# A change to a kernel

A Trainium2 kernel in Tile for eight cores. Each change is traced through the code before it is run; then its result is given, and at the end why.

## The inputs

From the reference program:

~~~python
kernel_name = 'mk_conv_attn_hybrid_d2_conv_nchw512_r4_e19f9f'
~~~

The reference program's inputs, by name, type and shape, before any split over the cores:

~~~text
x: bfloat16 [16, 128, 16, 16]
L0_conv_Wq: bfloat16 [128, 128, 3, 3]
L0_conv_Wk: bfloat16 [128, 128, 3, 3]
L0_conv_Wv: bfloat16 [128, 128, 3, 3]
L0_conv_Wc: bfloat16 [128, 128, 3, 3]
L0_conv_gamma: bfloat16 [128]
L0_conv_beta: bfloat16 [128]
L1_attn_wq_s: bfloat16 [128, 128]
L1_attn_wk_s: bfloat16 [128, 128]
L1_attn_wv_r: bfloat16 [128, 32]
L1_attn_wq_r: bfloat16 [128, 128]
L1_attn_wk_ret: bfloat16 [16, 16]
L1_attn_w_out: bfloat16 [128, 128]
L1_ffn_Wg: bfloat16 [128, 8]
L1_ffn_W1: bfloat16 [8, 128, 512]
L1_ffn_W2: bfloat16 [8, 512, 128]
~~~

## The kernel

This version passes the check below.

~~~python
import numpy as np
import ml_dtypes
from contextlib import ExitStack
from concourse import mybir
import concourse.bass as bass
from concourse.libnrt import PhysicalAddress, get_dma_mask_from_physical, logical_to_physical_core_id
BF = mybir.dt.bfloat16
F32 = mybir.dt.float32
U32 = mybir.dt.uint32
ACT = mybir.ActivationFunctionType
ALU = mybir.AluOpType
AX = mybir.AxisListType
GROUPS = [list(range(8))]
COUNT = int(np.float32(128).view(np.int32))
WHY = "the core index is in range(8), so the clamped row is in range"
def input_shard_spec():
    return {}
def _consts():
    p = np.arange(128)
    ident = np.eye(128)
    center = np.eye(128) - 1.0 / 128
    ones = np.full((128, 128), 1.0 / 128)
    maskneg = np.where((p[:, None] % 8) == (p[None, :] // 16), 0.0, -1e30)
    block = ((p[:, None] // 16) == (p[None, :] // 16)).astype(np.float64)
    rep = ((p[:, None] % 16) == (p[None, :] % 16)).astype(np.float64) * (p[:, None] < 16)
    c = np.concatenate([ident, center, ones, maskneg, block, rep], axis=1).astype(ml_dtypes.bfloat16)
    nl = (p // 8) % 2
    g = [(nl == n).astype(np.float32)[:, None] / (64 * 512) * np.ones((1, 128), np.float32) for n in range(2)]
    g.append(np.tile(np.arange(8, dtype=np.float32)[None], (128, 1)))
    g.append((p % 32 == 16).astype(np.float32)[:, None])
    return c, np.ascontiguousarray(np.concatenate(g, axis=1).astype(np.float32))
def kernel(tc, ins, outs):
    nc = tc.nc
    out = outs[0]
    x = ins["x"]
    cnp, gnp = _consts()
    cten = nc.inline_tensor(cnp, name="kconst_bf")
    gten = nc.inline_tensor(gnp, name="kconst_g")
    with ExitStack() as es:
        msched = es.enter_context(ExitStack())
        msched.enter_context(tc.manual_schedule())
        sb = es.enter_context(tc.sbuf_pool(name="sb", bufs=1))
        es0 = es.enter_context(ExitStack())
        ps0 = es0.enter_context(tc.psum_pool(name="ps0", bufs=8))
        warm = sb.tile([128, 512], BF, name="warm")
        nc.vector.memset(warm[:].bitcast(U32), 0)
        pid = nc.sync.partition_id()
        pidv = nc.vector.partition_id()
        pidp = nc.gpsimd.partition_id()
        def psP(shape, dt=F32):
            return ps0.tile(shape, dt, name="psP", tag="P", bufs=8)
        cst = sb.tile([128, 6, 128], BF, name="cst")
        xl = sb.tile([128, 16, 4, 16], BF, name="xl")
        wn = [sb.tile([128, 128, 9], BF, name=f"wn{i}") for i in range(4)]
        G = sb.tile([128, 265], F32, name="G")
        wsrc = [ins[w].rearrange("o i a b -> o (i a b)") for w in ("L0_conv_Wq", "L0_conv_Wk", "L0_conv_Wv", "L0_conv_Wc")]
        def wload(eng, i):
            eng.dma_start(out=wn[i][:].rearrange("p a b -> p (a b)"), in_=wsrc[i])
        nc.scalar.dma_start(out=cst[:].rearrange("p a b -> p (a b)")[:, 0:128], in_=cten[:, 0:128])
        wload(nc.scalar, 0)
        nc.scalar.preload_act_table_set("natural_log_exp_and_others")
        start = nc.s_assert_within(nc.sync.snap(2 * pid - 1 + (pid == 0) - (pid == 7)), 0, 12, skip_runtime_bounds_check_because=WHY)
        nc.sync.dma_start(out=xl[:], in_=x.rearrange("n c h w -> c n h w")[:, :, bass.ds(start, 4), :])
        wload(nc.sync, 1)
        wload(nc.sync, 2)
        nc.sync.dma_start(out=cst[:].rearrange("p a b -> p (a b)")[:, 128:768], in_=cten[:, 128:768])
        wqs = sb.tile([128, 8, 16], BF, name="wqs")
        wks = sb.tile([128, 8, 16], BF, name="wks")
        nc.sync.dma_start(out=wqs[:].rearrange("p a b -> p (a b)"), in_=ins["L1_attn_wq_s"][:, :])
        nc.sync.dma_start(out=wks[:].rearrange("p a b -> p (a b)"), in_=ins["L1_attn_wk_s"][:, :])
        wload(nc.sync, 3)
        xo = sb.tile([128, 2, 256], BF, name="xo")
        nc.sync.dma_start(out=xo[:], in_=x.rearrange("n c h w -> c n (h w)")[:, bass.ds(2 * pid, 2), :])
        wqr = sb.tile([128, 128], BF, name="wqr")
        wvr = sb.tile([128, 32], BF, name="wvr")
        wout = sb.tile([128, 128], BF, name="wout")
        wkr = sb.tile([16, 16], BF, name="wkr")
        gb = sb.tile([128, 2], BF, name="gb")
        wg = sb.tile([128, 8], BF, name="wg")
        pn = sb.tile([128, 16, 6, 18], BF, name="pn")
        pv = sb.tile([128, 6, 18, 16], BF, name="pv")
        nc.vector.memset(pn[:].rearrange("p a b c -> p (a b c)").bitcast(U32), 0)
        nc.gpsimd.memset(pv[:].rearrange("p a b c -> p (a b c)").bitcast(U32), 0)
        eps5 = sb.tile([128, 1], F32, name="eps5")
        nc.vector.memset(eps5[:], 1e-5)
        nhalf = sb.tile([128, 2], F32, name="nhalf")
        nc.vector.memset(nhalf[:], -0.5)
        rv = nc.s_assert_within(nc.vector.snap(1 + (pidv == 0) - (pidv == 7)), 0, 2, skip_runtime_bounds_check_because=WHY)
        rp = nc.s_assert_within(nc.gpsimd.snap(1 + (pidp == 0) - (pidp == 7)), 0, 2, skip_runtime_bounds_check_because=WHY)
        imk = [[sb.tile([128, 18, 16], BF, name=f"im{b}{k}") for k in range(3)] for b in range(2)]
        ev = sb.tile([128, 16, 256], BF, name="ev")
        wqp = sb.tile([128, 8, 32], BF, name="wqp")
        wkp = sb.tile([128, 8, 32], BF, name="wkp")
        rva = [sb.tile([128, 2, 33], BF, name=f"rva{b}") for b in range(2)]
        wcat = sb.tile([128, 160], BF, name="wcat")
        nc.gpsimd.dma_start(out=wqr[:], in_=ins["L1_attn_wq_r"][:, :])
        nc.gpsimd.dma_start(out=wkr[:], in_=ins["L1_attn_wk_ret"][:, :])
        nc.gpsimd.dma_start(out=wvr[:], in_=ins["L1_attn_wv_r"][:, :])
        nc.gpsimd.dma_start(out=G[:], in_=gten[:, :])
        for b in range(2):
            for k in range(3):
                nc.gpsimd.memset(imk[b][k][:].rearrange("p b c -> p (b c)").bitcast(U32), 0)
        nc.gpsimd.tensor_copy(pv[:, bass.ds(rp, 4), 1:17, :], xl[:].rearrange("c n r w -> c r w n"))
        nc.scalar.dma_start(out=gb[:, 0:1], in_=ins["L0_conv_gamma"].rearrange("(p o) -> p o", o=1))
        nc.scalar.dma_start(out=gb[:, 1:2], in_=ins["L0_conv_beta"].rearrange("(p o) -> p o", o=1))
        nc.sync.dma_start(out=wout[:], in_=ins["L1_attn_w_out"][:, :])
        nc.sync.dma_start(out=wg[:], in_=ins["L1_ffn_Wg"][:, :])
        w1 = sb.tile([128, 8, 512], BF, name="w1")
        w2 = sb.tile([128, 8, 4, 128], BF, name="w2")
        for q in range(2):
            s = slice(4 * q, 4 * q + 4)
            nc.sync.dma_start(out=w1[:, s, :], in_=ins["L1_ffn_W1"].rearrange("e d f -> d e f")[:, s, :])
            nc.sync.dma_start(out=w2[:, s, :, :], in_=ins["L1_ffn_W2"].rearrange("e (p k) d -> p e k d", k=4)[:, s, :, :])
        nc.gpsimd.memset(wqp[:].rearrange("p a b -> p (a b)").bitcast(U32), 0)
        nc.gpsimd.memset(wkp[:].rearrange("p a b -> p (a b)").bitcast(U32), 0)
        for b in range(2):
            nc.gpsimd.memset(rva[b][:], 1.0)
        nc.gpsimd.tensor_copy(wcat[:, 128:144], wvr[:, 16:32])
        nc.gpsimd.tensor_tensor(wcat[:, 144:160], wvr[:, 0:16], wvr[:, 16:32], ALU.subtract)
        nc.gpsimd.tensor_copy(wqp[:, :, 0:16], wqs[:])
        nc.gpsimd.tensor_copy(wkp[:, :, 0:16], wks[:])
        nc.gpsimd.memset(ev[:].rearrange("p a b -> p (a b)").bitcast(U32), 0)
        gbf = sb.tile([128, 2], F32, name="gbf")
        nc.gpsimd.tensor_copy(gbf[:], gb[:])
        bmf = sb.tile([128, 128], F32, name="bmf")
        nc.gpsimd.tensor_copy(bmf[:], cst[:, 4, :])
        ones16 = G[:, 264:265]
        nm = sb.tile([128, 2, 4, 32], BF, name="nm")
        nc.gpsimd.memset(nm[:].rearrange("p a b c -> p (a b c)").bitcast(U32), 0)
        ident = cst[:, 0, :]
        cent = cst[:, 1, :]
        onesm = cst[:, 2, :]
        mneg = cst[:, 3, :]
        bmask = cst[:, 4, :]
        rep = cst[0:16, 5, :]
        iota = G[:, 256:264]
        wpd = psP([128, 512])
        def dummy(n, m=512, pd=wpd):
            for _ in range(n):
                nc.tensor.matmul(pd[:, 0:m], warm[:, 0:128], warm[:, 0:m], start=True, stop=True)
        wt = [[sb.tile([128, 5 - z, 128], BF, name=f"wt{i}{z}") for z in range(2)] for i in range(4)]
        def tap(w, t):
            return w[t // 5][:, t % 5, :]
        def wtrans_pe(i):
            pts = [psP([128, 5 - z, 128], BF) for z in range(2)]
            for t in range(9):
                nc.tensor.transpose(pts[t // 5][:, t % 5, :], wn[i][:, :, t], ident)
            return pts
        gk = sb.tile([128, 2, 128], BF, name="gk")
        gp = sb.tile([128, 2, 128], BF, name="gp")
        gr = sb.tile([128, 128], F32, name="gr")
        gs = sb.tile([128, 1], F32, name="gs")
        gl = sb.tile([1, 128], F32, name="gl")
        gc = sb.tile([1, 1], F32, name="gc")
        def gram():
            pg = psP([128, 2, 128])
            for z, w in enumerate((wqs, wks)):
                nc.tensor.matmul(pg[:, z, :], w[:].rearrange("p a b -> p (a b)"), w[:].rearrange("p a b -> p (a b)"), start=True, stop=True)
            nc.vector.tensor_tensor(gk[:], pg[:], bmask.unsqueeze(1).to_broadcast([128, 2, 128]), ALU.mult)
        def conv_qk(i):
            p = psP([128, 16, 2, 16])
            for t in range(9):
                if i == 1 and t == 5:
                    gram()
                kh, kw = t // 3, t % 3
                nc.tensor.matmul(p[:], tap(wt[i], t), pn[:, :, 1 + kh:3 + kh, kw:kw + 16], start=(t == 0), stop=(t == 8))
            return p[:].rearrange("c n r w -> c n (r w)")
        dummy(6)
        pt0 = wtrans_pe(0)
        nc.scalar.copy(wt[0][0][:], pt0[0][:])
        nc.vector.tensor_copy(wt[0][1][:], pt0[1][:])
        nc.vector.tensor_copy(pn[:, :, bass.ds(rv, 4), 1:17], xl[:])
        dummy(3)
        pq = conv_qk(0)
        pt1 = wtrans_pe(1)
        nc.scalar.copy(wt[1][0][:], pt1[0][:])
        nc.vector.tensor_copy(wt[1][1][:], pt1[1][:])
        pt2 = wtrans_pe(2)
        q_ = sb.tile([128, 4, 128], BF, name="q_")
        nc.scalar.activation(q_[:].rearrange("c a (n x) -> c a n x", x=8), pq.rearrange("c n (a x) -> c a n x", x=8), ACT.Copy, scale=float(1.0 / np.sqrt(128.0)))
        pk = conv_qk(1)
        nc.vector.tensor_copy(wt[2][1][:], pt2[1][:])
        nc.scalar.copy(wt[2][0][:], pt2[0][:])
        pg2 = psP([128, 2, 128])
        for z in range(2):
            nc.tensor.matmul(pg2[:, z, :], gk[:, z, :], gk[:, 1 - z, :], start=True, stop=True)
        nc.vector.tensor_copy(gp[:], pg2[:])
        k_ = sb.tile([128, 4, 128], BF, name="k_")
        nc.scalar.copy(k_[:].rearrange("c a (x n) -> c (a x) n", x=8), pk.rearrange("c n w -> c w n"))
        pvt = [psP([128, 2, 128]) for _ in range(2)]
        def conv_v(a):
            r, h = a // 2, a % 2
            for t in range(9):
                kh, kw = t // 3, t % 3
                nc.tensor.matmul(pvt[r][:, h, :], pv[:, 1 + r + kh, kw + 8 * h:kw + 8 * h + 8, :].rearrange("c w n -> c (w n)"), tap(wt[2], t), start=(t == 0), stop=(t == 8))
        conv_v(0)
        pS = [psP([128, 2, 128]) for _ in range(2)]
        for a in range(4):
            nc.tensor.matmul(pS[a // 2][:, a % 2, :], ident, mneg, start=True, stop=False)
            nc.tensor.matmul(pS[a // 2][:, a % 2, :], q_[:, a, :], k_[:, a, :], start=False, stop=True)
        conv_v(1)
        conv_v(2)
        pg3 = psP([128, 2, 128])
        for z in range(2):
            nc.tensor.matmul(pg3[:, z, :], gp[:, 1 - z, :], gp[:, z, :], start=True, stop=True)
        conv_v(3)
        nmax = [sb.tile([128, 2], F32, name=f"nmax{r}") for r in range(2)]
        E = [sb.tile([128, 2, 128], BF, name=f"E{r}") for r in range(2)]
        ssum = [sb.tile([128, 2], F32, name=f"ssum{r}") for r in range(2)]
        rs = [sb.tile([128, 2], F32, name=f"rs{r}") for r in range(2)]
        vt = [sb.tile([128, 2, 128], BF, name=f"vt{r}") for r in range(2)]
        ET = [sb.tile([128, 2, 128], BF, name=f"ET{r}") for r in range(2)]
        a2a = sb.tile([128, 4, 128], BF, name="a2a")
        for r in range(2):
            nc.vector.tensor_reduce(nmax[r][:], pS[r][:], AX.X, ALU.max, negate=True)
        for r in range(2):
            for h in range(2):
                nc.scalar.activation(E[r][:, h, :], pS[r][:, h, :], ACT.Exp, bias=nmax[r][:, h:h + 1], accum_out=ssum[r][:, h:h + 1])
        nc.vector.tensor_copy(vt[0][:], pvt[0][:])
        gq = sb.tile([128, 128], F32, name="gq")
        nc.vector.tensor_copy(gq[:], pg3[:, 1])
        nc.vector.scalar_tensor_tensor(gr[:], pg3[:, 0], 1.0, gq[:], ALU.mult, ALU.mult, accum_out=gs[:])
        nc.vector.tensor_copy(vt[1][:], pvt[1][:])
        pK = psP([128, 16])
        nc.tensor.matmul(pK[:], rep, wkr[:], start=True, stop=True)
        pE = [psP([128, 2, 128], BF) for _ in range(2)]
        pV = [psP([128, 2, 128]) for _ in range(2)]
        for r in range(2):
            for h in range(2):
                nc.tensor.transpose(pE[r][:, h, :], E[r][:, h, :], ident)
        pg4 = psP([1, 128])
        nc.tensor.matmul(pg4[:], gs[:], bmf[:], start=True, stop=True)
        nc.vector.tensor_copy(ET[0][:], pE[0][:])
        nc.scalar.copy(ET[1][:], pE[1][:])
        for r in range(2):
            nc.vector.reciprocal(rs[r][:], ssum[r][:])
            for h in range(2):
                nc.tensor.matmul(pV[r][:, h, :], ET[r][:, h, :], vt[r][:, h, :], start=True, stop=True)
        nc.vector.tensor_tensor(a2a[:, 0:2], pV[0][:], rs[0][:].unsqueeze(2).to_broadcast([128, 2, 128]), ALU.mult)
        for h in range(2):
            nc.scalar.activation(a2a[:, 2 + h, :], pV[1][:, h, :], ACT.Copy, scale=rs[1][:, h:h + 1])
        y = sb.tile([128, 512], BF, name="y")
        with tc.collective(replica_groups=GROUPS, shared_outs=[y[:]], sems=1) as cc:
            (rsem,) = cc.sems
            inc = cc.remote_dma_broadcast_einops(y[:], a2a[:].rearrange("p a b -> p (a b)"), remote_sem=rsem, rearrange="R (S a) f -> S (R a) f")
            cc.wait_inc(rsem, inc, acquire=[y[:]])
        cc = es.enter_context(tc.collective(replica_groups=GROUPS, shared_outs=[ev[:]], sems=3))
        nc.vector.tensor_scalar(gl[:], pg4[:], 200.0, 0.0, ALU.is_lt, ALU.add, accum_out=gc[:])
        wkb = sb.tile([128, 8, 16], BF, name="wkb")
        nc.vector.tensor_tensor(wkb[:], bmask.rearrange("p (a b) -> p a b", a=8), pK[:].unsqueeze(1).to_broadcast([128, 8, 16]), ALU.mult)
        pt3 = wtrans_pe(3)
        nc.scalar.copy(wt[3][0][:], pt3[0][:])
        nc.scalar.copy(wt[3][1][:], pt3[1][:])
        pW = psP([128, 2, 128], BF)
        nc.tensor.transpose(pW[:, 0, :], wkb[:].rearrange("p a b -> p (a b)"), ident)
        nc.tensor.transpose(pW[:, 1, :], wqr[:], ident)
        wTT = sb.tile([128, 2, 128], BF, name="wTT")
        nc.vector.tensor_copy(wTT[:], pW[:])
        pU = psP([128, 128])
        nc.tensor.matmul(pU[:], wTT[:, 1, :], wTT[:, 0, :], start=True, stop=True)
        nc.scalar.copy(wcat[:, 0:128], pU[:])
        safe = nc.values_load(gc[0:1, 0:1].bitcast(mybir.dt.int32), min_val=0, max_val=COUNT, skip_runtime_bounds_check_because="it counts 128 comparisons")
        es0.close()
        msched.close()
        def rest(exact, es):
            msched = es.enter_context(ExitStack())
            msched.enter_context(tc.manual_schedule())
            sb = es.enter_context(tc.sbuf_pool(name="sb1", bufs=1))
            wk = es.enter_context(tc.sbuf_pool(name="wk", bufs=2))
            ps = es.enter_context(tc.psum_pool(name="ps", bufs=2, reuse_waits="tile"))
            def psA(shape, dt=F32):
                return ps.tile(shape, dt, name="psA", tag="A", bufs=2)
            def psC(shape, dt=F32):
                return ps.tile(shape, dt, name="psC", tag="C", bufs=4)
            e2 = sb.tile([128, 2], F32, name="e2")
            pT = psC([128, 2, 8, 2, 2, 8], BF)
            pdm = psC([128, 512])
            dummy(3, pd=pdm)
            ysq = sb.tile([128, 512], BF, name="ysq")
            nc.vector.tensor_reduce(e2[:, 0:1], y[:], AX.X, ALU.add)
            nc.scalar.activation(ysq[:], y[:], ACT.Square, accum_out=e2[:, 1:2])
            for a in range(4):
                nc.tensor.transpose(pT[:, :, :, a // 2, a % 2, :].rearrange("c n R x -> c R n x"), y[:, a * 128:(a + 1) * 128], ident)
            pG = psC([128, 2, 2])
            dummy(2, pd=pdm)
            for n in range(2):
                nc.tensor.matmul(pG[:, n, :], G[:, n * 128:(n + 1) * 128], e2[:], start=True, stop=True)
            dummy(6, pd=pdm)
            mm = sb.tile([128, 2, 2], F32, name="mm")
            nc.vector.tensor_copy(mm[:], pG[:])
            var = sb.tile([128, 2], F32, name="var")
            for n in range(2):
                nc.vector.scalar_tensor_tensor(var[:, n:n + 1], mm[:, n, 0:1], mm[:, n, 0:1], mm[:, n, 1:2], ALU.mult, ALU.subtract)
            rstd = sb.tile([128, 2], F32, name="rstd")
            nc.scalar.activation(rstd[:], var[:], ACT.Ln, bias=eps5[:], scale=-1.0)
            nc.scalar.activation(rstd[:], rstd[:], ACT.Exp, scale=-0.5)
            z_ = [sb.tile([128, 16, 16], F32, name=f"z{n}") for n in range(2)]
            nc.vector.tensor_scalar(z_[0][:].rearrange("c a b -> c (a b)"), pT[:, 0].rearrange("c R r h x -> c (R r h x)"), mm[:, 0, 0:1], None, ALU.subtract)
            sc = sb.tile([128, 2], F32, name="sc")
            nc.vector.tensor_scalar(sc[:], rstd[:], gbf[:, 0:1], None, ALU.mult)
            nc.vector.tensor_scalar(z_[1][:].rearrange("c a b -> c (a b)"), pT[:, 1].rearrange("c R r h x -> c (R r h x)"), mm[:, 1, 0:1], None, ALU.subtract)
            for n in range(2):
                nc.scalar.activation(imk[n][1][:, 1:17, :], z_[n][:], ACT.Relu, bias=gbf[:, 1:2], scale=sc[:, n:n + 1])
                nc.vector.tensor_copy(imk[n][0][:, 1:17, 1:16], imk[n][1][:, 1:17, 0:15])
                nc.vector.tensor_copy(imk[n][2][:, 1:17, 0:15], imk[n][1][:, 1:17, 1:16])
            t1 = [sb.tile([128, 128], F32, name=f"t1{v}") for v in range(4)]
            mv1 = [sb.tile([128, 2, 2], F32, name=f"mv1{b}") for b in range(2)]
            rst1 = [sb.tile([128, 2], F32, name=f"rst1{b}") for b in range(2)]
            nmr = [sb.tile([128, 1], F32, name=f"nmr{b}") for b in range(2)]
            xt1 = [sb.tile([128, 128], BF, name=f"xt1{v}") for v in range(4)]
            xn1 = [sb.tile([128, 256], BF, name=f"xn1{b}") for b in range(2)]
            sqt = [[sb.tile([128, 2, 128], BF, name=f"sq{b}{i}") for i in range(2)] for b in range(2)]
            skt = [sb.tile([128, 2, 256], BF, name=f"sk{b}") for b in range(2)]
            u = [sb.tile([128, 2, 8, 16], F32, name=f"u{b}") for b in range(2)]
            X = {}
            def xconv(v):
                b, i = v // 2, v % 2
                X[v] = (psA if b == 0 else psC)([128, 128])
                nc.tensor.matmul(X[v][:], xo[:, b, 128 * i:128 * i + 128], ident, start=True, stop=False)
                for n, t in enumerate((1, 4, 7, 0, 3, 6, 2, 5, 8)):
                    kh, kw = t // 3, t % 3
                    nc.tensor.matmul(X[v][:], imk[b][kw][:, kh + 8 * i:kh + 8 * i + 8, :].rearrange("c h w -> c (h w)"), tap(wt[3], t), start=False, stop=(n == 8))
            def stats1(v):
                b, i = v // 2, v % 2
                st = wk.tile([128, 6], F32, name="st1")
                nc.vector.bn_stats(st[:], X[v][:])
                nc.vector.bn_aggr(mv1[b][:, i, :], st[:])
            def rsqrt1(b):
                nc.scalar.activation(rst1[b][:], mv1[b][:, :, 1], ACT.Ln, bias=eps5[:])
                nc.scalar.activation(rst1[b][:], rst1[b][:], ACT.Exp, scale=-0.5)
            def norm1(b):
                nc.vector.scalar_tensor_tensor(nmr[b][:], mv1[b][:, 1, 0:1], -1.0, rst1[b][:, 1:2], ALU.mult, ALU.mult)
                nc.vector.tensor_scalar(xt1[2 * b][:], X[2 * b][:], mv1[b][:, 0, 0:1], rst1[b][:, 0:1], ALU.subtract, ALU.mult)
                nc.scalar.activation(xt1[2 * b + 1][:], X[2 * b + 1][:], ACT.Identity, bias=nmr[b][:], scale=rst1[b][:, 1:2])
            def trans1(b):
                p = psC([128, 2, 128], BF)
                for i in range(2):
                    nc.tensor.transpose(p[:, i], xt1[2 * b + i][:], ident)
                nc.vector.tensor_copy(xn1[b][:], p[:].rearrange("c a b -> c (a b)"))
            def keep1(v):
                nc.scalar.copy(t1[v][:], X[v][:])
            def qk_pe(b):
                pq, pk = psC([128, 2, 256]), psC([128, 2, 256])
                for w, p in ((wkp, pk), (wqp, pq)):
                    for g in range(2):
                        nc.tensor.matmul(p[:, g], w[:, 4 * g:4 * g + 4, :].rearrange("p a b -> p (a b)"), xn1[b][:], start=True, stop=True)
                return pq, pk
            def q_ev(b, i, pq, act):
                if act:
                    nc.scalar.activation(sqt[b][i][:], pq[:, :, i * 128:(i + 1) * 128], ACT.Copy, scale=0.25)
                else:
                    nc.vector.tensor_scalar(sqt[b][i][:], pq[:, :, i * 128:(i + 1) * 128], 0.25, None, ALU.mult)
            def k_ev(b, pk):
                nc.vector.tensor_copy(skt[b][:], pk[:])
            def guard(b):
                if exact:
                    nc.vector.tensor_scalar(skt[b][:], skt[b][:], ones16, None, ALU.add)
                    for i in range(2):
                        for g in range(2):
                            pm = psA([128, 4, 256])
                            for h in range(4):
                                o = 32 * h
                                nc.tensor.matmul(pm[:, h, :], sqt[b][i][o:o + 16, g, :], skt[b][o:o + 16, g, :], start=True, stop=True)
                            nc.vector.tensor_reduce(nm[:, g, :, 16], pm[:], AX.X, ALU.max, negate=True)
                        pn_ = psA([128, 2, 128], BF)
                        for g in range(2):
                            nc.tensor.transpose(pn_[:, g, :], nm[:, g].rearrange("p a b -> p (a b)"), ident)
                        nc.vector.tensor_tensor(sqt[b][i][:], sqt[b][i][:], pn_[:], ALU.add)
            def u_pe(b):
                p = psC([128, 2, 256])
                for k in range(2):
                    nc.tensor.matmul(p[:, k, 0:160], xn1[b][:, k * 128:(k + 1) * 128], wcat[:], start=True, stop=True)
                return p
            def u_ev(b, p):
                nc.vector.tensor_copy(rva[b][:, :, 0:32], p[:, :, 128:160])
                nc.vector.tensor_copy(u[b][:].rearrange("p a b c -> p a (b c)"), p[:, :, 0:128])
            Es, Rs = {}, {}
            T = [{} for _ in range(4)]
            def sim(v, p):
                b, i = v // 2, v % 2
                pa = psA([128, 2, 2, 2, 128])
                for g in range(2):
                    for j in range(2):
                        for k in range(2):
                            o = 64 * p + 32 * k
                            nc.tensor.matmul(pa[:, k, g, j, :], skt[b][o:o + 32, g, j * 128:(j + 1) * 128], sqt[b][i][o:o + 32, g, :], start=True, stop=True)
                Ea = wk.tile([128, 2, 2, 2, 128], BF, name="Ea", bufs=4)
                nc.scalar.activation(Ea[:], pa[:], ACT.Exp)
                Es[v, p] = Ea
            def retr(v, p):
                b = v // 2
                if p == 0:
                    Rs[v] = psC([128, 8, 33])
                for g in range(2):
                    for k in range(2):
                        h = 4 * g + 2 * p + k
                        for j in range(2):
                            nc.tensor.matmul(Rs[v][:, h, :], Es[v, p][:, k, g, j, :], rva[b][:, j, :], start=(j == 0), stop=(j == 1))
            def tail_a(v):
                R = Rs[v]
                pr = wk.tile([128, 8, 16], F32, name="pr")
                rsm = wk.tile([128, 8], F32, name="rsm", bufs=3)
                dd = wk.tile([128, 8], F32, name="dd", bufs=3)
                nc.vector.tensor_tensor(pr[:], R[:, :, 16:32], u[v // 2][:, v % 2], ALU.mult)
                nc.vector.reciprocal(rsm[:], R[:, :, 32])
                nc.vector.tensor_reduce(dd[:], pr[:], AX.X, ALU.add)
                if v < 2:
                    nc.vector.scalar_tensor_tensor(dd[:], dd[:], -0.25, rsm[:], ALU.mult, ALU.mult)
                    nc.vector.tensor_scalar(dd[:], dd[:], 80.0, None, ALU.min)
                else:
                    nc.vector.tensor_tensor(dd[:], dd[:], rsm[:], ALU.mult)
                o2 = wk.tile([128, 8, 16], F32, name="o2", bufs=3)
                nc.vector.tensor_tensor(o2[:], R[:, :, 0:16], rsm[:].unsqueeze(2).to_broadcast([128, 8, 16]), ALU.mult)
                T[v].update(rsm=rsm, dd=dd, o2=o2)
            def tail_act(v):
                th = wk.tile([128, 8], F32, name="th")
                if v < 2:
                    nc.scalar.activation(th[:], T[v]["dd"][:], ACT.Exp)
                else:
                    nc.scalar.activation(th[:], T[v]["dd"][:], ACT.Tanh, scale=0.125)
                T[v]["th"] = th
            def tail_b(v):
                R, th, rsm = Rs[v], T[v]["th"], T[v]["rsm"]
                w0 = wk.tile([128, 8], F32, name="w0")
                if v < 2:
                    nc.vector.tensor_scalar(th[:], th[:], 1.0, None, ALU.add)
                    nc.vector.reciprocal(th[:], th[:])
                    nc.vector.tensor_tensor(w0[:], th[:], rsm[:], ALU.mult)
                else:
                    nc.vector.tensor_scalar(th[:], th[:], 0.5, 0.5, ALU.mult, ALU.add)
                    nc.vector.tensor_tensor(w0[:], th[:], rsm[:], ALU.mult)
                o1 = wk.tile([128, 8, 16], F32, name="o1")
                nc.vector.tensor_tensor(o1[:], R[:, :, 16:32], w0[:].unsqueeze(2).to_broadcast([128, 8, 16]), ALU.mult)
                ob = wk.tile([128, 128], BF, name="ob")
                nc.vector.tensor_tensor(ob[:].rearrange("p (h c) -> p h c", h=8), o1[:], T[v]["o2"][:], ALU.add)
                T[v]["ob"] = ob
            aos, xn2, cws = {}, {}, {}
            def tail_c(v, eng=None):
                pO = psC([128, 128], BF)
                nc.tensor.transpose(pO[:], T[v]["ob"][:], ident)
                aos[v] = sb.tile([128, 128], BF, name=f"ao{v}")
                (eng or nc.vector.tensor_copy)(aos[v][:], pO[:])
            t2 = [sb.tile([128, 128], F32, name=f"t2{v}") for v in range(4)]
            def tail_e(v):
                pX = psC([128, 128])
                st = wk.tile([128, 6], F32, name="st")
                mv = wk.tile([128, 2], F32, name="mv")
                nc.tensor.matmul(pX[:], aos[v][:], wout[:], start=True, stop=True)
                nc.vector.tensor_tensor(t2[v][:], pX[:], t1[v][:], ALU.add)
                nc.vector.bn_stats(st[:], t2[v][:])
                nc.vector.bn_aggr(mv[:], st[:])
                rst = wk.tile([128, 1], F32, name="rst2")
                nc.vector.tensor_scalar(rst[:], mv[:, 1:2], 1e-5, None, ALU.add)
                nc.gpsimd.tensor_tensor(rst[:], rst[:], nhalf[:, 0:1], ALU.pow)
                T[v].update(mv=mv, rst=rst)
            def tail_f(v):
                xt = wk.tile([128, 128], BF, name="xt")
                nc.vector.tensor_scalar(xt[:], t2[v][:], T[v]["mv"][:, 0:1], T[v]["rst"][:], ALU.subtract, ALU.mult)
                T[v]["xt"] = xt
            def tail_g(v, eng=None):
                pXT = psC([128, 128], BF)
                nc.tensor.transpose(pXT[:], T[v]["xt"][:], ident)
                xn2[v] = sb.tile([128, 128], BF, name=f"xn2{v}")
                (eng or nc.vector.tensor_copy)(xn2[v][:], pXT[:])
            def router_a(v):
                pL = psC([128, 8])
                nc.tensor.matmul(pL[:], xn2[v][:], wg[:], start=True, stop=True)
                L = wk.tile([128, 8], F32, name="L")
                nc.vector.tensor_copy(L[:], pL[:])
                srt = wk.tile([128, 8], F32, name="srt")
                idx = wk.tile([128, 8], U32, name="idx")
                nc.vector.max(srt[:], L[:])
                d12 = wk.tile([128, 1], F32, name="d12")
                nc.vector.tensor_tensor(d12[:], srt[:, 0:1], srt[:, 1:2], ALU.subtract)
                nc.vector.max_index(idx[:], srt[:], L[:])
                idf = wk.tile([128, 8], F32, name="idf")
                (nc.vector if v == 0 else nc.gpsimd).tensor_copy(idf[:], idx[:])
                T[v].update(d12=d12, idf=idf)
            def router_act(v):
                tw = wk.tile([128, 1], F32, name="tw")
                nc.scalar.activation(tw[:], T[v]["d12"][:], ACT.Tanh, scale=0.5)
                T[v]["tw"] = tw
            def router_b(v):
                eng = nc.vector if v == 0 else nc.gpsimd
                tw, idf = T[v]["tw"], T[v]["idf"]
                w12 = wk.tile([128, 2], F32, name="w12")
                eng.tensor_scalar(w12[:, 0:1], tw[:], 0.5, 0.5, ALU.mult, ALU.add)
                eng.tensor_scalar(w12[:, 1:2], tw[:], -0.5, 0.5, ALU.mult, ALU.add)
                c8 = wk.tile([128, 2, 8], F32, name="c8")
                for z in range(2):
                    eng.tensor_scalar(c8[:, z], iota, idf[:, z:z + 1], w12[:, z:z + 1], ALU.is_equal, ALU.mult)
                cws[v] = sb.tile([128, 8], F32, name=f"cw{v}")
                eng.tensor_tensor(cws[v][:], c8[:, 0], c8[:, 1], ALU.add)
            hs_, po_ = {}, {}
            acc = [[sb.tile([128, 128], F32, name=f"acc{v}{z}") for z in range(2)] for v in range(4)]
            accb = [sb.tile([128, 128], BF, name=f"accb{v}") for v in range(4)]
            t3 = [sb.tile([128, 256], BF, name=f"t3{b}") for b in range(2)]
            outv = out.rearrange("n c h w -> c n (h w)")
            def up(s):
                v, e0 = s // 4, 2 * (s % 4)
                pa = psA([128, 2, 4, 128])
                for e in range(2):
                    for f in range(4):
                        nc.tensor.matmul(pa[:, e, f, :], w1[:, e0 + e, :].rearrange("p (a k) -> p k a", k=4)[:, f, :], xn2[v][:], start=True, stop=True)
                hs = wk.tile([128, 2, 4, 128], BF, name="hs", bufs=3)
                nc.scalar.activation(hs[:], pa[:], ACT.Silu)
                hs_[s] = hs
            def down(s):
                v, e0 = s // 4, 2 * (s % 4)
                po = psC([128, 2, 128])
                for e in range(2):
                    for f in range(4):
                        nc.tensor.matmul(po[:, e, :], hs_[s][:, e, f, :], w2[:, e0 + e, f, :], start=(f == 0), stop=(f == 3))
                po_[s] = po
            def comb(s):
                v, e0 = s // 4, 2 * (s % 4)
                for e in range(2):
                    c = cws[v][:, e0 + e:e0 + e + 1]
                    if e0 == 0 and e == 1:
                        nc.vector.tensor_scalar(acc[v][1][:], po_[s][:, e], c, None, ALU.mult)
                    else:
                        prev = t2[v] if e0 == 0 else acc[v][e]
                        nc.vector.scalar_tensor_tensor(acc[v][e][:], po_[s][:, e], c, prev[:], ALU.mult, ALU.add)
            def finish(v):
                b, ks = v // 2, slice(128 * (v % 2), 128 * (v % 2) + 128)
                (nc.vector if v == 3 else nc.gpsimd).tensor_tensor(accb[v][:], acc[v][0][:], acc[v][1][:], ALU.add)
                pF = psC([128, 128], BF)
                nc.tensor.transpose(pF[:], accb[v][:], ident)
                nc.vector.tensor_copy(t3[b][:, ks], pF[:])
            def gather(z):
                b = 0 if z == 0 else 1
                ks = (slice(0, 256), slice(0, 128), slice(128, 256))[z]
                evb = ev[:].rearrange("p (m b) f -> p b m f", b=2)[:, b]
                rsem = cc.sems[z]
                for arm in tc.SwitchCoreId(engines=[mybir.EngineType.Pool], n=128):
                    me = arm.logical % 8
                    base = arm.logical - me
                    tgt = PhysicalAddress.from_phys(logical_to_physical_core_id(base), arm.pa.node_id)
                    if me != 0:
                        mask = get_dma_mask_from_physical(arm.pa.phys, tgt.phys)
                        cc.remote_dma(ev[:, 2 * me + b, ks], t3[b][:, ks], remote_sem=rsem, pid=tgt.pnc, routing_id=tgt.rid, dma_engine_mask=mask)
                    else:
                        tot = 0
                        for m in range(1, 8):
                            tot += bin(get_dma_mask_from_physical(logical_to_physical_core_id(base + m), tgt.phys)).count("1")
                        if z == 0:
                            cc.wait_entry_barrier(synchronizes=[ev[:]])
                        cc.wait_inc(rsem, tot, acquire=[evb[:, :, ks]])
                if z != 1:
                    ov = outv.rearrange("c (m b) f -> c b m f", b=2)[:, b]
                    nc.sync.dma_start(out=ov[:, 0], in_=t3[b][:])
                    nc.sync.dma_start(out=ov[:, 1:8], in_=evb[:, 1:8])
            msched.close()
            msched.enter_context(tc.manual_schedule(engines={mybir.EngineType.Activation, mybir.EngineType.SP}))
            for v in range(4):
                xconv(v)
            stats1(0)
            stats1(1)
            rsqrt1(0)
            norm1(0)
            stats1(2)
            stats1(3)
            trans1(0)
            keep1(0)
            keep1(1)
            rsqrt1(1)
            qk0 = qk_pe(0)
            k_ev(0, qk0[1])
            q_ev(0, 0, qk0[0], True)
            q_ev(0, 1, qk0[0], True)
            guard(0)
            norm1(1)
            sim(0, 0)
            pu0 = u_pe(0)
            sim(0, 1)
            trans1(1)
            u_ev(0, pu0)
            keep1(2)
            keep1(3)
            qk1 = qk_pe(1)
            k_ev(1, qk1[1])
            q_ev(1, 0, qk1[0], False)
            q_ev(1, 1, qk1[0], False)
            guard(1)
            sim(1, 0)
            retr(0, 0)
            sim(1, 1)
            retr(0, 1)
            pu1 = u_pe(1)
            tail_a(0)
            u_ev(1, pu1)
            tail_act(0)
            sim(2, 0)
            retr(1, 0)
            tail_b(0)
            sim(2, 1)
            retr(1, 1)
            tail_a(1)
            sim(3, 0)
            retr(2, 0)
            tail_c(0)
            tail_act(1)
            sim(3, 1)
            tail_e(0)
            retr(2, 1)
            tail_b(1)
            retr(3, 0)
            tail_c(1)
            tail_f(0)
            tail_e(1)
            retr(3, 1)
            tail_g(0)
            tail_a(2)
            up(0)
            router_a(0)
            router_act(0)
            tail_act(2)
            up(1)
            tail_f(1)
            tail_g(1)
            router_b(0)
            up(2)
            tail_b(2)
            down(0)
            tail_a(3)
            tail_act(3)
            comb(0)
            up(3)
            router_a(1)
            tail_c(2, nc.scalar.copy)
            down(1)
            comb(1)
            tail_b(3)
            router_act(1)
            up(4)
            router_b(1)
            down(2)
            tail_e(2)
            comb(2)
            up(5)
            tail_c(3, nc.scalar.copy)
            tail_f(2)
            down(3)
            comb(3)
            tail_e(3)
            up(6)
            tail_g(2)
            finish(0)
            down(4)
            comb(4)
            tail_f(3)
            up(7)
            router_a(2)
            tail_g(3)
            down(5)
            comb(5)
            router_act(2)
            up(8)
            router_b(2)
            router_a(3)
            down(6)
            comb(6)
            router_act(3)
            up(9)
            router_b(3)
            down(7)
            comb(7)
            up(10)
            finish(1)
            gather(0)
            down(8)
            comb(8)
            for s in range(11, 16):
                up(s)
                down(s - 2)
                comb(s - 2)
                if s == 14:
                    finish(2)
                    gather(1)
            down(14)
            comb(14)
            down(15)
            comb(15)
            finish(3)
            gather(2)
        with tc.If(safe >= COUNT) as branch:
            with ExitStack() as arm:
                rest(False, arm)
        with branch.Else():
            with ExitStack() as arm:
                rest(True, arm)
~~~

## The check

Each version is built for the chip and then run in the instruction-level simulator with its race detector on. The run must end, and the outputs must be finite and agree with the reference within bounds. A version can fail by a data race, a semaphore race, a deadlock, NaN or inf, wrong values, a read of memory that it has not written, or a refusal by the build. The simulator fills memory that was never written with NaN and refuses most reads of bytes that still belong to an earlier tile. Tile gives a tile its slot at its first write; tiles of one tag take their slots in the order in which the code first writes them, while other ready work may be reordered; a deadlock over slots is found when the kernel is built.

## Change 1, to the kernel above

~~~diff
--- before.py
+++ after.py
@@ -245,7 +245,7 @@
             inc = cc.remote_dma_broadcast_einops(y[:], a2a[:].rearrange("p a b -> p (a b)"), remote_sem=rsem, rearrange="R (S a) f -> S (R a) f")
             cc.wait_inc(rsem, inc, acquire=[y[:]])
         cc = es.enter_context(tc.collective(replica_groups=GROUPS, shared_outs=[ev[:]], sems=3))
-        nc.vector.tensor_scalar(gl[:], pg4[:], 200.0, 0.0, ALU.is_lt, ALU.add, accum_out=gc[:])
+        nc.vector.tensor_scalar(gl[:], pg4[:], 0.001, 0.0, ALU.is_lt, ALU.add, accum_out=gc[:])
         wkb = sb.tile([128, 8, 16], BF, name="wkb")
         nc.vector.tensor_tensor(wkb[:], bmask.rearrange("p (a b) -> p a b", a=8), pK[:].unsqueeze(1).to_broadcast([128, 8, 16]), ALU.mult)
         pt3 = wtrans_pe(3)
~~~

### Trace

1. The diff has one hunk. In `nc.vector.tensor_scalar(gl[:], pg4[:], 0.001, 0.0, ALU.is_lt, ALU.add, accum_out=gc[:])` the immediate falls from 200.0 to 0.001. It touches `gl` [1,128], `pg4` (PSUM, [1,128]) and `gc` [1,1]; no shape, tag or semaphore changes.

2. What does `gc` feed? `safe = nc.values_load(gc[0:1, 0:1].bitcast(...))` and `tc.If(safe >= COUNT)`. COUNT is the bit pattern of 128.0. Positive floats order like their bits, so the fast arm needs all 128 comparisons true. A count of 0 to 128 stays within min_val 0 and max_val COUNT. That closes the load.

3. What is compared? `gk` holds per-head Grams Gq and Gk. `gp` holds GqGk and GkGq, and `pg3` holds their squares. The `gs` row sums of the elementwise product, summed per 16-row block by `bmf`, give tr((GqGk)^4), the sum of the eighth powers of the singular values of Wq Wk^T. At 200 the largest is below 1.94; with normalized rows (norm squared about 128) and factor 0.25 the logits stay below about 62, safe for a bare Exp. At 0.001 every singular value must be below 0.42. Weights of scale near 1/sqrt(128) give values around 1 or more, so the Else arm, `rest(True, arm)`, is then taken. The weight scale is not printed; a scale near 0.02 would keep the fast arm.

4. Can cores disagree on the arm? The sum depends on `wqs` and `wks`, loaded whole on each core. All take one arm, and each arm issues the same `gather` calls. This closes.

5. Is the exact arithmetic right? `guard(b)` adds `ones16`, 1 at p % 32 == 16. `wkp` is zero in columns 16:32 of each head, so that row of `skt` becomes 1. The reduce writes -max to `nm[:, g, :, 16]`. Transposing [128, 4*32] puts it on row 32h+16 of `pn_`, and the add puts it into `sqt`, which was 0 there. `sim` contracts 32 rows, giving S - max. `rsm` is the reciprocal of column 32 of the same R, so the shift cancels. The other `nm` columns were zeroed by the GpSimd memset. Values close.

6. Space and slots: `pm` is [128,4,256] fp32, 4096 B, two banks, equal to `pa` in tag A. `pn_` is 512 B. Two A slots take four banks and four C slots take four. Both arms were already in the passing build, so slot order is unchanged. `nm` is rewritten for i=1 only after the transposes for i=0, an ordering Tile tracks.

7. Which banks do the matmuls of `pm` write? For h=0 the operands are `sqt[b][i][0:16, g, :]` and `skt[b][0:16, g, :]`, output bytes 0..1023. For h=1 they start at partition 32, with output bytes 1024..2047, the same 2 KiB bank. For h=2 and h=3 they start at 64 and 96, and both go to the second bank. All write 128 output partitions, hence all four quadrants.

8. Is anything between h=0 and h=1? They are adjacent on TensorE: K=16 in row group 0, then K=16 in row group 1. The Trainium skill's page on TensorE says matmuls in distinct row groups run concurrently, starting about 4 ns apart. The PSUM page says two TensorE writes from different row tiles of one tiling mode into one bank and quadrant raise a collision, and that software must synchronize them. Tile gives two TensorE instructions queue order only. Each writes 256 columns, so the overlap is long.

9. Does `sim` have the same exposure? `pa[:, k, g, j, :]` gives each k 2*2*128*4 = 2048 B, one bank. k=0 at row 64p and k=1 at 64p+32 therefore use different banks. The other p uses another tile. The fast arm avoids the conflict; `guard` does not.

10. Does `start=True` on h=1 harm h=0? It clears written bits, not data, and nothing accumulates in `pm`. This closes.

11. Weighing: the arithmetic, slots and branch agreement hold. The certain fault, once the Else arm runs, is the pair h=0, h=1 (and h=2, h=3) in one bank from different row tiles. What remains uncertain is whether the weights exceed the new threshold and whether the detector treats row-tile writes as a conflict. The forecast is a PSUM bank conflict in `guard`, with a pass as the near alternative.

Verdict before the run: it fails with a data race (chance of passing: 45 in 100).

### Result

The version failed with a data race.

~~~text
concourse.bass_interp.WorkerRaceCondition: Worker process crashed during simulation: 1 (exit code 1), 2 (exit code 1), 3 (exit code 1), 4 (exit code 1), 5 (exit code 1), 6 (exit code 1), 7 (exit code 1), 8 (exit code 1)
Worker 1 raised bass_rust.PsumBankConflict: PSUM bank conflict (core 0): PE WRITE(psA_1993) and the earlier PE WRITE(psA_1993) both use PSUM bank 4, partitions 0-31, and nothing orders them: the earlier instruction is PE instruction #385 and engine PE is only synchronized with PE instructions through #375. PSUM collision: two Tensor Engine matmuls from different row tiles (stationary operands at SBUF partitions 0 and 32, tiling mode 32x128) write the same PSUM bank quadrant (partitions 0-127 and 0-127) without ordering. The PE array runs different row tiles of one tiling mode concurrently; on  [cut]
Prior Instruction I-1994 :  PE Matmult wait:S[DVE_88]>=49 out=[dt.float32@psA_1993_set:[[1024, 128], [1, 256]]] in=[dt.bfloat16@sk0_1889_set:[[512, 16], [1, 256]], dt.bfloat16@sq00_1885_set:[[256, 16], [1, 128]]] start_tensor_calc=True stop_tensor_calc=True tile_size=(32, 128) tile_position=(0, 0) ldweights=False  layer=timed_kernel
Current Instruction I-1995 :  PE Matmult out=[dt.float32@psA_1993_set+256:[[1024, 128], [1, 256]]] in=[dt.bfloat16@sk0_1889_set+16384:[[512, 16], [1, 256]], dt.bfloat16@sq00_1885_set+8192:[[256, 16], [1, 128]]] start_tensor_calc=True stop_tensor_calc=True tile_size=(32, 128) tile_position=(32, 0) ldweights=False  layer=timed_kernel
Prior Instruction Traceback:
File "kernel.py", line 691, in kernel
rest(True, arm)
File "kernel.py", line 571, in rest
guard(0)
File "kernel.py", line 363, in guard
nc.tensor.matmul(pm[:, h, :], sqt[b][i][o:o + 16, g, :], skt[b][o:o + 16, g, :], start=True, stop=True)
~~~

## Trying a fix

Steps 7 and 8 found this fault: I-1994 (h=0, stationary partitions 0) and I-1995 (h=1, partitions 32, offset +256) share bank 4 of `psA_1993`. The message's collision text is cut. A repair gives each head its own bank; `sim` already does so.

~~~diff
--- before.py
+++ after.py
@@ -358,9 +358,10 @@
                     for i in range(2):
                         for g in range(2):
-                            pm = psA([128, 4, 256])
-                            for h in range(4):
-                                o = 32 * h
-                                nc.tensor.matmul(pm[:, h, :], sqt[b][i][o:o + 16, g, :], skt[b][o:o + 16, g, :], start=True, stop=True)
-                            nc.vector.tensor_reduce(nm[:, g, :, 16], pm[:], AX.X, ALU.max, negate=True)
+                            for p in range(2):
+                                pm = psA([128, 2, 512])
+                                for k in range(2):
+                                    o = 64 * p + 32 * k
+                                    nc.tensor.matmul(pm[:, k, 0:256], sqt[b][i][o:o + 16, g, :], skt[b][o:o + 16, g, :], start=True, stop=True)
+                                nc.vector.tensor_reduce(nm[:, g, 2 * p:2 * p + 2, 16], pm[:, :, 0:256], AX.X, ALU.max, negate=True)
                         pn_ = psA([128, 2, 128], BF)
                         for g in range(2):
~~~

Each `pm` still takes 4096 bytes, the two banks of an A slot, and each bank now receives one matmul. A later `pm` or `pn_` in that slot waits for the reduce that read it. The unwritten halves are never read, and `nm` gets the same four columns. More A tiles pass through, but each is released by its own reduce. The main risk is a second fault in the Else arm, hidden so far. Chance of passing: 88 in 100.

The patched version passed the check.

The run confirms that one matmul per bank of each `pm` closes the conflict and that the Else arm's outputs agree; the patched version was not run on a chip. The patch cures the fault and keeps the 0.001 threshold, at the price of two `pm` tiles and two reduces per `g` for one. "`sim` already does so" is false: `pa[:, k, g, j, :]` puts two heads, one per `g`, in each bank, from one row tile.

## Why change 1 failed

The Trainium skill's PSUM page decides the case: TensorE writes from different row tiles of one tiling mode into one bank and quadrant need an order that software supplies, and Tile leaves two TensorE instructions in queue order. A chip would show the fault too: that page reports error 1004, measured at four or more fp32 columns per matmul, and here there are 256. The kernel above holds the same lines; the 200.0 threshold kept it out of that arm.

The trace in hindsight. Steps 7 and 8 decided it, and both hold. Step 9 found that `sim` keeps different row tiles in different banks; the patched version does so too, with a single head in each bank of a `pm`. Step 3 left open whether the weights exceed the new threshold, a guess about scale; the traceback through `rest(True, arm)` settles it. Step 11's doubt whether the detector treats row-tile writes as a conflict is settled too.

To carry over. When a change to a threshold sends execution into an arm that the passing run skipped, trace that arm anew; for matmuls from different row tiles of one tiling mode that nothing but queue order orders, adjacent or not, work out the PSUM bank and the quadrants of each output: no two may share both.
